# Moving the attention output weight out of the packed constants into its own SBUF tensor, with matching load counts and a wait before the second phase

A Trainium2 kernel in raw Bass, reviewed for correctness before it was run.

## The reference

~~~python
import numpy as np
import jax
import jax.numpy as jnp
def _softmax(x, axis=-1):
    return jax.nn.softmax(x, axis=axis)
def _gelu(x):
    return jax.nn.gelu(x, approximate=True)
def _silu(x):
    return jax.nn.silu(x)
def _sigmoid(x):
    return jax.nn.sigmoid(x)
def _layernorm(x, axis=-1, eps=1e-05):
    m = jnp.mean(x, axis=axis, keepdims=True)
    v = jnp.var(x, axis=axis, keepdims=True)
    return (x - m) / jnp.sqrt(v + eps)
def _scatter_add(tgt, idx, src, axis=0):
    return tgt.at[idx].add(src)
def _segment_sum(src, seg, n):
    return jax.ops.segment_sum(src, seg, n)
kernel_name = 'mk_early_fusion_d1_tok_img768_r4_2a2ab4'
def setup_inputs(seed: int=0):
    np.random.seed(seed)
    _w = jnp.asarray
    def _rec_inputs():
        import jax
        import jax.numpy as jnp
        _rk = jax.random.key(seed)
        x = -0.00016672 + 0.999947 * jax.random.normal(jax.random.fold_in(_rk, 1), (32, 3, 96, 96), jnp.float32)
        txt = -0.0020558 + 1.41328 * jax.random.normal(jax.random.fold_in(_rk, 2), (32, 128, 192), jnp.float32)
        return (x, txt)
    x, txt = _rec_inputs()
    def _L0_tok_setup():
        import jax, jax.numpy as jnp
        import numpy as np
        B, C, H, W = (64, 3, 96, 96)
        P = 16
        NH, NW = (H // P, W // P)
        N = NH * NW
        PATCH_DIM = C * P * P
        DIM = 192
        def _layernorm(x, g, b, eps=1e-05):
            mu = jnp.mean(x, axis=-1, keepdims=True)
            var = jnp.var(x, axis=-1, keepdims=True)
            return (x - mu) * jax.lax.rsqrt(var + eps) * g + b
        key = jax.random.key(seed)
        ks = jax.random.split(key, 8)
        img = jax.random.normal(ks[0], (B, C, H, W), dtype=jnp.float32)
        ln1_g = jnp.ones((PATCH_DIM,), jnp.float32)
        ln1_b = jnp.zeros((PATCH_DIM,), jnp.float32)
        W_lin = jax.random.normal(ks[1], (PATCH_DIM, DIM), jnp.float32) / np.sqrt(PATCH_DIM)
        b_lin = jnp.zeros((DIM,), jnp.float32)
        ln2_g = jnp.ones((DIM,), jnp.float32)
        ln2_b = jnp.zeros((DIM,), jnp.float32)
        pos_embedding = jax.random.normal(ks[2], (1, N + 1, DIM), jnp.float32)
        cls_token = jax.random.normal(ks[3], (1, 1, DIM), jnp.float32)
        return {'img': img, 'ln1_g': ln1_g, 'ln1_b': ln1_b, 'W_lin': W_lin, 'b_lin': b_lin, 'ln2_g': ln2_g, 'ln2_b': ln2_b, 'pos_embedding': pos_embedding, 'cls_token': cls_token}
    _L0_tok_all = _L0_tok_setup()
    _L0_tok_in = {k: v for k, v in _L0_tok_all.items() if k in ('ln1_g', 'ln1_b', 'W_lin', 'b_lin', 'ln2_g', 'ln2_b', 'pos_embedding', 'cls_token')}
    del _L0_tok_all
    def _L0_attn_setup():
        import jax, jax.numpy as jnp
        import numpy as np
        import math
        B, S, D = (4, 1024, 192)
        key = jax.random.key(seed)
        ks = jax.random.split(key, 7)
        sc = 0.02
        return {'x': jax.random.normal(ks[0], (B, S, D), dtype=jnp.float32), 'Wq': jax.random.normal(ks[1], (D, D), dtype=jnp.float32) * sc, 'bq': jax.random.normal(ks[2], (D,), dtype=jnp.float32) * sc, 'Wk': jax.random.normal(ks[3], (D, D), dtype=jnp.float32) * sc, 'bk': jax.random.normal(ks[4], (D,), dtype=jnp.float32) * sc, 'Wv': jax.random.normal(ks[5], (D, D), dtype=jnp.float32) * sc, 'bv': jax.random.normal(ks[6], (D,), dtype=jnp.float32) * sc}
    _L0_attn_all = _L0_attn_setup()
    _L0_attn_in = {k: v for k, v in _L0_attn_all.items() if k in ('Wq', 'bq', 'Wk', 'bk', 'Wv', 'bv')}
    del _L0_attn_all
    def _L0_ffn_setup():
        import jax, jax.numpy as jnp
        import numpy as np
        E = 192
        H = 12
        D = E // H
        HID = 768
        NEXP = 4
        TOPK = 2
        EPS = 1e-05
        def _ln(x, g, b):
            m = jnp.mean(x, axis=-1, keepdims=True)
            v = jnp.mean(jnp.square(x - m), axis=-1, keepdims=True)
            return (x - m) * jax.lax.rsqrt(v + EPS) * g + b
        key = jax.random.key(seed)
        ks = jax.random.split(key, 10)
        s = 0.02
        return {'x': jax.random.normal(ks[0], (8, 256, E), jnp.float32), 'ln1_g': jnp.ones((E,), jnp.float32), 'ln1_b': jnp.zeros((E,), jnp.float32), 'in_w': jax.random.normal(ks[1], (3 * E, E), jnp.float32) * s, 'in_b': jnp.zeros((3 * E,), jnp.float32), 'out_w': jax.random.normal(ks[2], (E, E), jnp.float32) * s, 'out_b': jnp.zeros((E,), jnp.float32), 'mlp_w1': jax.random.normal(ks[3], (E, HID), jnp.float32) * s, 'mlp_b1': jnp.zeros((HID,), jnp.float32), 'mlp_w2': jax.random.normal(ks[4], (HID, E), jnp.float32) * s, 'mlp_b2': jnp.zeros((E,), jnp.float32), 'ln2_g': jnp.ones((E,), jnp.float32), 'ln2_b': jnp.zeros((E,), jnp.float32), 'gate_w': jax.random.normal(ks[5], (NEXP, E), jnp.float32) * s, 'gate_b': jnp.zeros((NEXP,), jnp.float32), 'exp_w1': jax.random.normal(ks[6], (NEXP, E, HID), jnp.float32) * s, 'exp_b1': jnp.zeros((NEXP, HID), jnp.float32), 'exp_w2': jax.random.normal(ks[7], (NEXP, HID, E), jnp.float32) * s, 'exp_b2': jnp.zeros((NEXP, E), jnp.float32)}
    _L0_ffn_all = _L0_ffn_setup()
    _L0_ffn_in = {k: v for k, v in _L0_ffn_all.items() if k in ('ln1_g', 'ln1_b', 'in_w', 'in_b', 'out_w', 'out_b', 'mlp_w1', 'mlp_b1', 'mlp_w2', 'mlp_b2', 'ln2_g', 'ln2_b', 'gate_w', 'gate_b', 'exp_w1', 'exp_b1', 'exp_w2', 'exp_b2')}
    del _L0_ffn_all
    return {'x': x, 'txt': txt, 'L0_tok_ln1_g': _L0_tok_in['ln1_g'], 'L0_tok_ln1_b': _L0_tok_in['ln1_b'], 'L0_tok_W_lin': _L0_tok_in['W_lin'], 'L0_tok_b_lin': _L0_tok_in['b_lin'], 'L0_tok_ln2_g': _L0_tok_in['ln2_g'], 'L0_tok_ln2_b': _L0_tok_in['ln2_b'], 'L0_tok_pos_embedding': _L0_tok_in['pos_embedding'], 'L0_tok_cls_token': _L0_tok_in['cls_token'], 'L0_attn_Wq': _L0_attn_in['Wq'], 'L0_attn_bq': _L0_attn_in['bq'], 'L0_attn_Wk': _L0_attn_in['Wk'], 'L0_attn_bk': _L0_attn_in['bk'], 'L0_attn_Wv': _L0_attn_in['Wv'], 'L0_attn_bv': _L0_attn_in['bv'], 'L0_ffn_ln1_g': _L0_ffn_in['ln1_g'], 'L0_ffn_ln1_b': _L0_ffn_in['ln1_b'], 'L0_ffn_in_w': _L0_ffn_in['in_w'], 'L0_ffn_in_b': _L0_ffn_in['in_b'], 'L0_ffn_out_w': _L0_ffn_in['out_w'], 'L0_ffn_out_b': _L0_ffn_in['out_b'], 'L0_ffn_mlp_w1': _L0_ffn_in['mlp_w1'], 'L0_ffn_mlp_b1': _L0_ffn_in['mlp_b1'], 'L0_ffn_mlp_w2': _L0_ffn_in['mlp_w2'], 'L0_ffn_mlp_b2': _L0_ffn_in['mlp_b2'], 'L0_ffn_ln2_g': _L0_ffn_in['ln2_g'], 'L0_ffn_ln2_b': _L0_ffn_in['ln2_b'], 'L0_ffn_gate_w': _L0_ffn_in['gate_w'], 'L0_ffn_gate_b': _L0_ffn_in['gate_b'], 'L0_ffn_exp_w1': _L0_ffn_in['exp_w1'], 'L0_ffn_exp_b1': _L0_ffn_in['exp_b1'], 'L0_ffn_exp_w2': _L0_ffn_in['exp_w2'], 'L0_ffn_exp_b2': _L0_ffn_in['exp_b2']}
def reference(x, txt, L0_tok_ln1_g, L0_tok_ln1_b, L0_tok_W_lin, L0_tok_b_lin, L0_tok_ln2_g, L0_tok_ln2_b, L0_tok_pos_embedding, L0_tok_cls_token, L0_attn_Wq, L0_attn_bq, L0_attn_Wk, L0_attn_bk, L0_attn_Wv, L0_attn_bv, L0_ffn_ln1_g, L0_ffn_ln1_b, L0_ffn_in_w, L0_ffn_in_b, L0_ffn_out_w, L0_ffn_out_b, L0_ffn_mlp_w1, L0_ffn_mlp_b1, L0_ffn_mlp_w2, L0_ffn_mlp_b2, L0_ffn_ln2_g, L0_ffn_ln2_b, L0_ffn_gate_w, L0_ffn_gate_b, L0_ffn_exp_w1, L0_ffn_exp_b1, L0_ffn_exp_w2, L0_ffn_exp_b2):
    import jax
    import jax.numpy as jnp
    def _L0_tok_ref(img, ln1_g, ln1_b, W_lin, b_lin, ln2_g, ln2_b, pos_embedding, cls_token):
        import jax, jax.numpy as jnp
        import numpy as np
        B, C, H, W = (64, 3, 96, 96)
        P = 16
        NH, NW = (H // P, W // P)
        N = NH * NW
        PATCH_DIM = C * P * P
        DIM = 192
        def _layernorm(x, g, b, eps=1e-05):
            mu = jnp.mean(x, axis=-1, keepdims=True)
            var = jnp.var(x, axis=-1, keepdims=True)
            return (x - mu) * jax.lax.rsqrt(var + eps) * g + b
        b = img.shape[0]
        x = img.reshape(b, C, NH, P, NW, P)
        x = jnp.transpose(x, (0, 2, 4, 3, 5, 1))
        x = x.reshape(b, N, PATCH_DIM)
        x = _layernorm(x, ln1_g, ln1_b)
        x = jnp.einsum('bnp,pd->bnd', x, W_lin) + b_lin
        x = _layernorm(x, ln2_g, ln2_b)
        cls = jnp.broadcast_to(cls_token, (b, 1, DIM))
        x = jnp.concatenate([cls, x], axis=1)
        x = x + pos_embedding[:, :N + 1]
        return x
    def _L0_attn_ref(x, Wq, bq, Wk, bk, Wv, bv):
        import jax, jax.numpy as jnp
        import numpy as np
        import math
        B, S, D = (4, 1024, 192)
        q = jnp.einsum('bsd,ed->bse', x, Wq) + bq
        k = jnp.einsum('bsd,ed->bse', x, Wk) + bk
        v = jnp.einsum('bsd,ed->bse', x, Wv) + bv
        scale = 1.0 / math.sqrt(x.shape[-1])
        scores = jnp.einsum('bsd,btd->bst', q, k) * scale
        return jnp.einsum('bst,btd->bsd', scores, v)
    def _L0_ffn_ref(x, ln1_g, ln1_b, in_w, in_b, out_w, out_b, mlp_w1, mlp_b1, mlp_w2, mlp_b2, ln2_g, ln2_b, gate_w, gate_b, exp_w1, exp_b1, exp_w2, exp_b2):
        import jax, jax.numpy as jnp
        import numpy as np
        E = 192
        H = 12
        D = E // H
        HID = 768
        NEXP = 4
        TOPK = 2
        EPS = 1e-05
        def _ln(x, g, b):
            m = jnp.mean(x, axis=-1, keepdims=True)
            v = jnp.mean(jnp.square(x - m), axis=-1, keepdims=True)
            return (x - m) * jax.lax.rsqrt(v + EPS) * g + b
        B, N, _ = x.shape
        h = _ln(x, ln1_g, ln1_b)
        qkv = h @ in_w.T + in_b
        q, k, v = jnp.split(qkv, 3, axis=-1)
        q = q.reshape(B, N, H, D)
        k = k.reshape(B, N, H, D)
        v = v.reshape(B, N, H, D)
        scores = jnp.einsum('bqhd,bkhd->bhqk', q, k) / jnp.sqrt(jnp.float32(D))
        attn = jax.nn.softmax(scores, axis=-1)
        ctx = jnp.einsum('bhqk,bkhd->bqhd', attn, v).reshape(B, N, E)
        x = x + ctx @ out_w.T + out_b
        x = x + jax.nn.gelu(x @ mlp_w1 + mlp_b1, approximate=False) @ mlp_w2 + mlp_b2
        xm = _ln(x, ln2_g, ln2_b)
        logits = xm @ gate_w.T + gate_b
        topv, topi = jax.lax.top_k(logits, TOPK)
        gates = jax.nn.softmax(topv, axis=-1)
        onehot = jax.nn.one_hot(topi, NEXP, dtype=x.dtype)
        comb = jnp.einsum('bnk,bnke->bne', gates, onehot)
        moe_out = jnp.zeros_like(x)
        for e in range(NEXP):
            he = jax.nn.gelu(xm @ exp_w1[e] + exp_b1[e], approximate=False)
            oe = he @ exp_w2[e] + exp_b2[e]
            moe_out = moe_out + comb[..., e:e + 1] * oe
        return x + moe_out
    h = _L0_tok_ref(x, L0_tok_ln1_g, L0_tok_ln1_b, L0_tok_W_lin, L0_tok_b_lin, L0_tok_ln2_g, L0_tok_ln2_b, L0_tok_pos_embedding, L0_tok_cls_token)
    h = jnp.concatenate([h, txt], axis=1)
    h = h + _L0_attn_ref(_layernorm(h, axis=-1), L0_attn_Wq, L0_attn_bq, L0_attn_Wk, L0_attn_bk, L0_attn_Wv, L0_attn_bv)
    h = h + _L0_ffn_ref(_layernorm(h, axis=-1), L0_ffn_ln1_g, L0_ffn_ln1_b, L0_ffn_in_w, L0_ffn_in_b, L0_ffn_out_w, L0_ffn_out_b, L0_ffn_mlp_w1, L0_ffn_mlp_b1, L0_ffn_mlp_w2, L0_ffn_mlp_b2, L0_ffn_ln2_g, L0_ffn_ln2_b, L0_ffn_gate_w, L0_ffn_gate_b, L0_ffn_exp_w1, L0_ffn_exp_b1, L0_ffn_exp_w2, L0_ffn_exp_b2)
    return h
_drawn_inputs = setup_inputs
def setup_inputs(seed=0):
    import zlib
    import numpy as np
    out = dict(_drawn_inputs(seed))
    spreads = {'L0_tok_ln1_g': (1.0, 0.2),
     'L0_tok_ln1_b': (0.0, 0.269),
     'L0_tok_b_lin': (0.0, 0.1),
     'L0_tok_ln2_g': (1.0, 0.2),
     'L0_tok_ln2_b': (0.0, 0.1),
     'L0_ffn_ln1_g': (1.0, 0.6),
     'L0_ffn_ln1_b': (0.0, 0.8),
     'L0_ffn_in_b': (0.0, 0.682),
     'L0_ffn_out_b': (0.0, 0.445),
     'L0_ffn_mlp_b1': (0.0, 0.549),
     'L0_ffn_mlp_b2': (0.0, 0.398),
     'L0_ffn_ln2_g': (1.0, 0.6),
     'L0_ffn_ln2_b': (0.0, 0.8),
     'L0_ffn_gate_b': (0.0, 0.412),
     'L0_ffn_exp_b1': (0.0, 0.8),
     'L0_ffn_exp_b2': (0.0, 0.289)}
    factors = {'L0_attn_bq': 2.724,
     'L0_attn_bk': 2.902,
     'L0_attn_bv': 2.884,
     'L0_ffn_in_w': 8.0,
     'L0_ffn_out_w': 4.411,
     'L0_ffn_exp_w1': 2.723}
    for name, (base, spread) in spreads.items():
        noise = np.random.default_rng([zlib.crc32(name.encode()), seed]).standard_normal(out[name].shape)
        drawn = base * np.exp(spread * noise) if base else spread * noise
        out[name] = jnp.asarray(drawn.astype(out[name].dtype))
    for name, factor in factors.items():
        out[name] = (out[name] * factor).astype(out[name].dtype)
    return out
~~~

## The kernel before

This version read memory that it had not written, or went out of bounds:

~~~text
RuntimeError: Attempt to read data for sbuf tensor consts (id: 14) accessed memory that's potentially conflicting with
  - w1r (line 60, 
~~~

Parts that the change does not touch are left out, as marked.

~~~python
from contextlib import ExitStack
import numpy as np
import concourse.bass as bass
from concourse import mybir
F32 = mybir.dt.float32
F32R = mybir.dt.float32r
ALU = mybir.AluOpType
ACT = mybir.ActivationFunctionType
AX_X = mybir.AxisListType.X
P = 128
B = 32
NPATCH = 36
NIMG = NPATCH + 1
NTXT = 128
S = NIMG + NTXT
D = 192
DA = D + 1
PD = 768
HID = 768
NH = 12
HD = D // NH
NE = 4
NF = NE + 1
PAIRS = B // 2
KP = PD // P
KH = HID // P
KD = (128, 64)
KA = (128, 65)
EPS = 1e-5
TB = 120
TG = 4
GT = TB * TG
GROUPS = B * S // GT
assert GROUPS * GT == B * S
PXW = NTXT + 64 + S
TILE_OF = (0, 2, 1)
HEAD_SCALE = float(HD) ** -0.5
CONST_COLS = (("wlin", (KP, D)), ("lnp_g", (KP,)), ("lnp_b", (KP,)), ("wqa", (2, DA)), ("wka", (2, DA)),
              ("wqk", (2, 6, NH // 3, 32)), ("wv", (2, D)), ("fg", (2,)), ("fb", (2,)),
              ("lin_bias", (D,)), ("g2m", (D,)), ("b2m", (D,)), ("clsb", (D,)), ("qkb", (6,)), ("vb", (D,)), ("wva", (2, D)),
              ("ow", (2, D)), ("ob", (D,)))
CONST_W = sum(int(np.prod(shape)) for _, shape in CONST_COLS)
class Steps:
    def __init__(self, sem, eng):
        self.sem, self.eng, self.base, self.k = sem, eng, 0, 0
    def at(self, base):
        self.base, self.k = base, 0
    def link(self, ins):
        self.k += 1
        ins.then_inc(self.sem, 1)
        self.eng.wait_ge(self.sem, self.base + self.k)
    def link_aggregate(self, ins, pad):
        self.link(ins)
        self.eng.memset(pad, 0.0)
def build_program(nc, a, out):
    ctx = ExitStack()
    def sem(name):
        return ctx.enter_context(nc.semaphore(name))
    def sb(stack, name, shape, dt=F32):
        return stack.enter_context(nc.sbuf_tensor(name, shape, dt))
    h1d = nc.dram_tensor("h1_scratch", [B, S, D], F32, kind="Internal").ap()
    x1d = nc.dram_tensor("x1_scratch", [B, S, D], F32, kind="Internal").ap()
    PS = ctx.enter_context(nc.psum_tensor("PS", [P, 8, 512], F32))
    ident = sb(ctx, "ident", [P, P])
    eps_half = sb(ctx, "minus_half", [P, 8])
    pad = sb(ctx, "pad", [P, 1])
    b1c = sb(ctx, "b1c", [P, NF, KH])
    g2c = sb(ctx, "g2c", [P, 2])
    b2c = sb(ctx, "b2c", [P, 2])
    gwf = sb(ctx, "gwf", [P, 2, NE])
    gbb = sb(ctx, "gbb", [P, NE])
    one = ExitStack()
    consts = sb(one, "consts", [P, CONST_W])
    runs, at = {}, 0
    for name, shape in CONST_COLS:
        n = int(np.prod(shape))
        runs[name] = consts[:, at:at + n]
        at += n
    wlin = runs["wlin"].rearrange("p (k d) -> p k d", k=KP)
    wqk = runs["wqk"].rearrange("p (k m j e) -> p k m j e", k=2, m=6, j=NH // 3)
    wqa, wka, wv, wva, ow = (runs[name].rearrange("p (k d) -> p k d", k=2) for name in ("wqa", "wka", "wv", "wva", "ow"))
    lnp_g, lnp_b, fg, fb = (runs[name] for name in ("lnp_g", "lnp_b", "fg", "fb"))
    lin_bias, g2m, b2m, clsb, qkb, vb, ob = (runs[name] for name in ("lin_bias", "g2m", "b2m", "clsb", "qkb", "vb", "ob"))
    AT = sb(one, "AT", [P, 2, DA])
    XP = sb(one, "XP", [P, PD])
    XN = sb(one, "XN", [P, PD])
    XNT = sb(one, "XNT", [P, KP, P])
    Y = sb(one, "Y", [P, D])
    Y2 = sb(one, "Y2", [P, D])
    H = sb(one, "H", [P, 3, D])
    XA = sb(one, "XA", [P, 3, DA])
    XAT = sb(one, "XAT", [P, 2, 2, D])
    GS = sb(one, "GS", [P, 2, 2, DA])
    T1 = sb(one, "T1", [P, 2, 2, D])
    PM = sb(one, "PM", [P, 2, 2, D])
    U = sb(one, "U", [P, 3, D])
    Z = sb(one, "Z", [P, 3, D])
    ZT = sb(one, "ZT", [P, 2, 2, D])
    UB = sb(one, "UB", [P, 3, D])
    parity = sb(one, "parity", [P, 2])
    qb = sb(one, "qb", [P, 3, 2])
    Q = sb(one, "Q", [P, 3, 2, 2, D])
    K = sb(one, "K", [P, 3, 2, D])
    VX = sb(one, "VX", [P, 2, 2, NH, 32])
    PX = sb(one, "PX", [P, 2, 3, PXW])
    CT = sb(one, "CT", [P, 3, 3 * P])
    rec = sb(one, "rec", [P, 3, NH])
    CN = sb(one, "CN", [P, 3, D])
    CNT = sb(one, "CNT", [P, 2, 3 * P])
    st = sb(one, "st", [P, 5, 3, 6])
    mv = sb(one, "mv", [P, 5, 3, 2])
    ve = sb(one, "ve", [P, 5, 3])
    rs = sb(one, "rs", [P, 5, 3])
    mx = sb(one, "mx", [P, 6, 6])
    nb = sb(one, "nb", [P, 6, 6])
    setup = ExitStack()
    lnp_rep = sb(setup, "lnp_rep", [P, KP, P])
    fb_rep = sb(setup, "fb_rep", [P, 2, P])
    vbT = sb(setup, "vbT", [P, 2, P])
    setup.close()
    PT = sb(one, "PT", [P, 6, 3, 2 * D])
    H1 = sb(one, "H1", [P, 3, D])
    X1 = sb(one, "X1", [P, 3, D])
    rb2 = sb(one, "rb2", [1, NF, D])
    rw1 = sb(one, "rw1", [P, NF, 2, HID])
    rw2 = sb(one, "rw2", [P, NF, KH, D])
    one.close()
    two = ctx
    w1r = sb(two, "w1r", [P, NF, 4, HID], F32R)
    w2r = sb(two, "w2r", [P, NF, KH, 2 * D], F32R)
    b2r = sb(two, "b2r", [33, NF, D], F32R)
    ones33 = sb(two, "ones33", [33, TB], F32R)
    onesf = sb(two, "onesf", [33, TB])
    gwr = sb(two, "gwr", [P, 4, NE], F32R)
    tri = sb(two, "tri", [P, NE, NE])
    X = sb(two, "X", [TB, TG, D])
    HH = sb(two, "HH", [TB, TG, D])
    ACC = sb(two, "ACC", [TB, TG, D])
    X2 = sb(two, "X2", [TB, TG, D])
    Z2 = sb(two, "Z2", [TB, TG, D])
    XH = sb(two, "XH", [P, 2, GT], F32R)
    XL = sb(two, "XL", [P, 2, GT], F32R)
    XS = sb(two, "XS", [P, 2, GT], F32R)
    ZF = sb(two, "ZF", [P, 2, GT])
    GF = sb(two, "GF", [P, 3, GT])
    GH = sb(two, "GH", [P, 2, KH, GT], F32R)
    GL = sb(two, "GL", [P, 2, KH, GT], F32R)
    st2 = sb(two, "st2", [TB, TG, 6])
    mv2 = sb(two, "mv2", [TB, TG, 2])
    ve2 = sb(two, "ve2", [TB, TG])
    rs2 = sb(two, "rs2", [TB, TG])
    lg = sb(two, "lg", [TB, TG, NE])
    gtm = sb(two, "gtm", [TB, TG, NE, NE])
    eqm = sb(two, "eqm", [TB, TG, NE, NE])
    rank = sb(two, "rank", [TB, TG, NE])
    top = sb(two, "top", [TB, TG])
    ldf = sb(two, "ldf", [TB, TG, NE])
    lex = sb(two, "lex", [TB, TG, NE])
    gex = sb(two, "gex", [TB, TG, NE])
    den = sb(two, "den", [TB, TG])
    comb = sb(two, "comb", [TB, TG, NE])
    euler = sb(two, "euler", [TB, TG, NE])
    const_in = sem("const_in")
    ident_ready = sem("ident_ready")
    zeroed = sem("zeroed")
# ... lines 166 to 204 left out
    ctxT2_ready = sem("ctxT2_ready")
    ctx_ps = sem("ctx_ps")
    ctx_ready = sem("ctx_ready")
    cnT_ps = sem("cnT_ps")
    cnT_ready = sem("cnT_ready")
    proj_ps = sem("proj_ps")
    x1_ready = sem("x1_ready")
    x1_stored = sem("x1_stored")
    phase_done = sem("phase_done")
    raw_in = [sem(f"raw_in{f}") for f in range(NF)]
    vec_in = sem("vec_in")
    w1hi_ready = sem("w1hi_ready")
    w1lo_ready = sem("w1lo_ready")
    w2hi_ready = sem("w2hi_ready")
    w2lo_ready = sem("w2lo_ready")
    x_in = sem("x_in")
    hh_in = sem("hh_in")
    actT_ps = sem("actT_ps")
    actT_hi = sem("actT_hi")
    actT_ready = sem("actT_ready")
    gate_ps = sem("gate_ps")
    ldiff_ready = sem("ldiff_ready")
    lexp_ready = sem("lexp_ready")
    up_ps = sem("up_ps")
    gelu_ready = sem("gelu_ready")
    high_ready = sem("high_ready")
    hid_ready = sem("hid_ready")
    down_ps = sem("down_ps")
    down_read = sem("down_read")
    var2_ready = sem("var2_ready")
    rstd2_ready = sem("rstd2_ready")
    z2_ready = sem("z2_ready")
    acc_init = sem("acc_init")
    out_ready = sem("out_ready")
    out_stored = sem("out_stored")
    def probT_views(g):
        u, c = g // 3, g % 3
        t, half = TILE_OF[u // 2], u % 2
        src = PS[:, 4 + g % 2, 0:3 * P]
        dst = PT[:, 3 * half + c, :, :]
        if t < 2:
            return dst[:, :, D * t:D * t + P], src.rearrange("p (h q) -> p h q", h=3)
        return dst.rearrange("p h (b q) -> p h b q", b=2)[:, :, :, P:D], src.rearrange("p (h b q) -> p h b q", h=3, b=2)
    UPS = NF * KH
    DOWNS = NF * TG
    HALF = (range(KH // 2), range(KH // 2, KH))
    def order(more):
        return (1, 0, 2, 3, 4) if more else (1, 2, 3, 4)
    def high_by_act(slot, m):
        return slot == 0
    def place(slot, more):
        return order(more).index(slot) % 2
    block = ctx.enter_context(nc.Block())
    NCONST = 2
    NVEC = 14
    def bc(ap, n):
        return ap.rearrange("(o d) -> o d", o=1).to_broadcast([n, ap.shape[-1]])
    @block.sync
    def _(sp):
        sp.wait_ge(zeroed, 1)
        def load_pair(i):
            for b in range(2):
                sp.dma_start(XP[64 * b + 1:64 * b + NIMG, :],
                             a["patches"][bass.ds(2 * i + b, 1)].rearrange("o n d -> (o n) d")).then_inc(patches_in, 16)
            sp.dma_start(H[:, 0:2, :], a["txt"][bass.ds(2 * i, 2)].rearrange("b p d -> p b d")).then_inc(txt_in, 16)
        half = sum(int(np.prod(shape)) for _, shape in CONST_COLS[:7])
        for run in (slice(0, half), slice(half, CONST_W)):
            sp.dma_start(consts[:, run], a["attn_const"][:, run]).then_inc(const_in, 16)
        load_pair(0)
        def store_tile(i, src, dst, done):
            sp.dma_start(dst[bass.ds(2 * i, 2), NIMG:S, :].rearrange("b p d -> p b d"), src[:, 0:2, :]).then_inc(done, 16)
            for b in range(2):
                sp.dma_start(dst[bass.ds(2 * i + b, 1), 0:NIMG, :].rearrange("o n d -> (o n) d"),
                             src[64 * b:64 * b + NIMG, 2, :]).then_inc(done, 16)
        def pair(i, more):
            sp.wait_ge(h1_ready, i + 1)
            store_tile(i, H1, h1d, h1_stored)
            if more:
                load_pair(i + 1)
        def x1_store(i):
            sp.wait_ge(x1_ready, i + 1)
            store_tile(i, X1, x1d, x1_stored)
        pair(0, True)
        nvec = [0]
        def vec(dst, src):
            sp.dma_start(dst, src).then_inc(vec_in, 16)
            nvec[0] += 1
        def load_raw(f):
            s = raw_in[f]
            w1 = a["mlp_w1"] if f == 0 else a["exp_w1"][f - 1]
            w2 = a["mlp_w2"] if f == 0 else a["exp_w2"][f - 1]
            sp.dma_start(rw1[:, f, 0, :], w1[0:P, :]).then_inc(s, 16)
            for r in range(2):
                sp.dma_start(rw1[64 * r:64 * r + 64, f, 1, :], w1[P:D, :]).then_inc(s, 16)
            sp.dma_start(rw2[:, f, :, :], w2.rearrange("(k p) d -> p k d", p=P)).then_inc(s, 16)
        vec(b1c[:, 0, :], a["mlp_b1"])
        vec(b1c[:, 1:NF, :], a["exp_b1"])
        for g, name in ((g2c, "f2_g"), (b2c, "f2_b")):
            vec(g[:, 0:1], a[name][0:P].rearrange("(p o) -> p o", o=1))
            for r in range(2):
                vec(g[64 * r:64 * r + 64, 1:2], a[name][P:D].rearrange("(p o) -> p o", o=1))
        vec(rb2[0:1, 0, :], a["mlp_b2"].rearrange("(o d) -> o d", o=1))
        vec(rb2[0:1, 1:NF, :], a["exp_b2"].rearrange("(o e) d -> o e d", o=1))
        vec(gwf[:, 0, :], a["gate_wT"][0:P, :])
        for r in range(2):
            vec(gwf[64 * r:64 * r + 64, 1, :], a["gate_wT"][P:D, :])
        vec(gbb[:, :], bc(a["gate_b"], P))
        for f in range(NF):
            load_raw(f)
        with sp.Fori(0, PAIRS - 2) as i:
            pair(i + 1, True)
            x1_store(i)
        pair(PAIRS - 1, False)
        x1_store(PAIRS - 2)
        x1_store(PAIRS - 1)
        sp.wait_ge(h1_stored, PAIRS * 48 + 1)
        sp.wait_ge(x1_stored, PAIRS * 48 + 1)
        def rows(t, n):
            return t.rearrange("b s d -> (b s) d")[bass.ds(n * GT, GT), :].rearrange("(a p) d -> p a d", p=TB)
        def load_x(n):
            sp.dma_start(X[:, :, :], rows(x1d, n)).then_inc(x_in, 16)
        def load_hh(n):
            sp.dma_start(HH[:, :, :], rows(h1d, n)).then_inc(hh_in, 16)
        def group(n, x_load, hh_load):
            if hh_load:
                sp.wait_ge(acc_init, n + 1)
                load_hh(n + 1)
            if x_load:
                sp.wait_ge(var2_ready, n + 2)
                load_x(n + 2)
            sp.wait_ge(out_ready, n + 1)
            sp.dma_start(rows(out, n), ACC[:, :, :]).then_inc(out_stored, 16)
        load_x(0)
        load_hh(0)
        sp.wait_ge(var2_ready, 1)
        load_x(1)
        with sp.Fori(0, GROUPS - 2) as n:
            group(n, True, True)
        group(GROUPS - 2, False, True)
        group(GROUPS - 1, False, False)
        sp.wait_ge(out_stored, GROUPS * 16 + 1)
        assert nvec[0] == NVEC, nvec
    @block.gpsimd
    def _(pool):
# ... lines 349 to 363 left out
        def pre(j, x1_before):
# ... lines 365 to 369 left out
            for t in range(3):
                last = nc.gpsimd.tensor_tensor(UB[:, t, :], U[:, t, :], ob[:, :], ALU.add)
            last.then_inc(ub_ready, 1)
        pre(0, None)
# ... lines 374 to 398 left out
    def _(act):
        def copy(dst, src, scale=1.0):
            return nc.scalar.activation(dst, src, ACT.Copy, scale=scale)
        act.wait_ge(setup_ps, 1)
        copy(AT[:, 0, :], PS[:, 0, 0:DA], float(D) ** -0.5)
        copy(AT[0:65, 1, :], PS[0:65, 0, DA:2 * DA], float(D) ** -0.5).then_inc(setup_act, 1)
        act.wait_ge(setup_ps, 4)
        copy(vbT[:, 0, :], PS[:, 5, 0:P])
        copy(vbT[0:64, 1, :], PS[0:64, 5, P:2 * P]).then_inc(setup_act, 1)
        def transposed(dst, bank, rows, ready):
            copy(dst[:, 0, :, :], PS[:, bank, 0:2 * D].rearrange("p (b c) -> p b c", b=2))
            copy(dst[0:rows, 1, :, :], PS[0:rows, bank + 1, 0:2 * D].rearrange("p (b c) -> p b c", b=2)).then_inc(ready, 1)
        def exps(i, u):
            act.wait_ge(max_ready, i * 6 + u + 1)
            if u >= 2:
                act.wait_ge(probT_ps, i * 18 + 3 * (u - 2) + 3)
            for c in range(3):
                for r in range(2):
# ... lines 417 to 420 left out
        def probsT(i, *gs):
            for g in gs:
                act.wait_ge(probT_ps, i * 18 + g + 1)
                copy(*probT_views(g)).then_inc(probT_act_ready, 1)
        def xnT(j):
            act.wait_ge(xnT_ps, j + 1)
            copy(XNT[:, 0:4, :], PS[:, 6, :].rearrange("p (k c) -> p k c", k=4))
            copy(XNT[:, 4:6, :], PS[:, 7, 0:2 * P].rearrange("p (k c) -> p k c", k=2)).then_inc(xnT_ready, 1)
        def xaT(j):
            act.wait_ge(xaT_ps, j + 1)
            transposed(XAT, 6, 65, xaT_ready)
        def lin_mat(j, step):
            dst, w = ((GS, DA), (T1, D), (PM, D))[step]
            for b in range(2):
                act.wait_ge(lin_mat_ps, j * 6 + 2 * step + b + 1)
                copy(dst[:, b, 0, 0:w], PS[:, 6 + b, 0:w])
                copy(dst[0:65, b, 1, 0:w], PS[0:65, 6 + b, w:2 * w]).then_inc(lin_mat_ready, 1)
        def zT(j):
            act.wait_ge(zT_ps, j + 1)
            transposed(ZT, 6, 64, zT_ready)
        def qk(j, ms):
            for m in ms:
                act.wait_ge(qk_ps, j * 6 + m + 1)
                src = PS[:, 6 + m % 2, 0:2 * D].rearrange("p (b c) -> p b c", b=2)
                if m % 2 == 0:
# ... lines 446 to 451 left out
        def contextsT(i, b):
            act.wait_ge(ctxT_ps, i * 2 + b + 1)
            src = PS[:, 2 * b, 0:2 * D].rearrange("p (c q) -> p c q", c=2)
            copy(CT[:, 0:2, P * b:P * b + P], src[:, :, 0:P])
            copy(CT[:, 0:2, 2 * P + 64 * b:2 * P + 64 * b + 64], src[:, :, P:D]).then_inc(ctxT_ready, 1)
        def normedT(i):
            act.wait_ge(cnT_ps, i + 1)
            copy(CNT[:, 0, :], PS[:, 0, 0:3 * P])
            copy(CNT[0:64, 1, :], PS[0:64, 1, 0:3 * P]).then_inc(cnT_ready, 1)
        def w1_high(f):
            if f == 0:
                act.wait_ge(v_ready, PAIRS)
                act.wait_ge(ub_ready, PAIRS)
            act.wait_ge(raw_in[f], 64)
            for k in range(2):
                last = copy(w1r[:, f, 2 * k, :], rw1[:, f, k, :])
# ... lines 468 to 487 left out
            pre or w1_high(2)
            pre and lin_mat(j, 1)
            pre and lin_mat(j, 2)
            core and exps(i, 5)
            core and probsT(i, 13)
            core and contextsT(i, 0)
            core and probsT(i, 15, 17)
            core and contextsT(i, 1)
            pre or w1_high(3)
            pre and zT(j)
            pre and qk(j, (0, 1))
            core and normedT(i)
            pre and qk(j, (2, 3, 4, 5))
        body(None, 0)
        with act.Fori(0, PAIRS - 1) as i:
            body(i, i + 1)
        body(PAIRS - 1, None)
        act.wait_ge(x1_ready, PAIRS)
        nc.scalar.activation(ones33[:, :], ident[0:33, 0:TB], ACT.Copy, scale=0.0, bias=1.0).then_inc(phase_done, 1)
        act.wait_ge(phase_done, 3)
        w2_high(0)
        w1_high(NF - 1)
        for f in range(1, NF):
            w2_high(f)
        def split_high(n, which):
            act.wait_ge(actT_ps, n * 2 + which + 1)
            if which == 0:
                copy(XH[:, which, :], PS[:, 0, 0:GT])
                copy(XS[0:64, which, :], PS[0:64, 1, 0:GT]).then_inc(actT_hi, 1)
                return
            for k, high in ((0, XH[:, which, :]), (1, XS[0:64, which, :])):
                for to in (ZF[0:KD[k], k, :], high):
                    last = nc.scalar.activation(to, PS[0:KD[k], k, 0:GT], ACT.Identity,
                                                bias=b2c[0:KD[k], k:k + 1], scale=g2c[0:KD[k], k:k + 1])
            last.then_inc(actT_hi, 1)
        def gelus(base, slot, at, ms=range(KH)):
            for m in ms:
                act.wait_ge(up_ps, base + m + 1)
                act.wait_ge(hid_ready, base + m + 1)
                nc.scalar.activation(GF[:, m % 3, :], PS[:, 2 + m % 2, 0:GT], ACT.Gelu,
                                     bias=b1c[:, slot, m:m + 1], scale=1.0).then_inc(gelu_ready, 1)
                if high_by_act(slot, m):
                    act.wait_ge(gelu_ready, base + m + 1 + 2)
                    copy(GH[:, at, m, :], GF[:, m % 3, :]).then_inc(high_ready, 1)
        def group(n, more):
            gelus(n * UPS + KH, 1, 0, HALF[0])
            if more:
                split_high(n + 1, 0)
            gelus(n * UPS + KH, 1, 0, HALF[1])
            for turn, slot in list(enumerate(order(more)))[1:]:
                gelus(n * UPS + KH + turn * KH, slot, turn % 2)
            if more:
                split_high(n + 1, 1)
        split_high(0, 0)
        gelus(0, 0, 0)
        split_high(0, 1)
        with act.Fori(0, GROUPS - 1) as n:
            group(n, True)
        group(GROUPS - 1, False)
    @block.vector
    def _(dve):
        steps = Steps(dve_step, dve)
        tt, ts, cp = nc.vector.tensor_tensor, nc.vector.tensor_scalar, nc.vector.tensor_copy
        stt = nc.vector.scalar_tensor_tensor
        for j in range(4):
            for r in range(2):
                last = nc.vector.memset(parity[32 * j:32 * j + 32, r:r + 1], float(j % 2 == r))
        steps.link(last)
        dve.wait_ge(const_in, NCONST * 16)
        cp(lnp_rep[:, :, :], lnp_b[:, :].unsqueeze(2).to_broadcast([P, KP, P]))
        cp(fb_rep[:, 0, :], fb[:, 0:1].to_broadcast([P, P]))
        cp(fb_rep[0:64, 1, :], fb[0:64, 1:2].to_broadcast([64, P])).then_inc(setup_dve, 1)
        tt(b2m[:, :], b2m[:, :], clsb[:, :], ALU.add)
        dve.wait_ge(setup_ps, 3)
        tt(lin_bias[:, :], lin_bias[:, :], PS[:, 2, 0:D], ALU.add)
        tt(qkb[:, :], qkb[:, :], PS[:, 3, 0:6], ALU.add)
        tt(vb[:, :], vb[:, :], PS[:, 4, 0:D], ALU.add).then_inc(setup_dve, 1)
        for k in range(KP):
            ts(wlin[:, k, :], wlin[:, k, :], lnp_g[:, k:k + 1], None, ALU.mult)
        for k in range(2):
            r = KD[k]
            ts(wqk[0:r, k, :, :, :], wqk[0:r, k, :, :, :], fg[0:r, k:k + 1], None, ALU.mult)
            ts(wv[0:r, k, :], wv[0:r, k, :], fg[0:r, k:k + 1], None, ALU.mult)
        dve.wait_ge(setup_ps, 5)
        steps.link(tt(ob[:, :], ob[:, :], PS[:, 6, 0:D], ALU.add))
        dve.wait_ge(pool_step, 4)
        tt(qb[:, :, :], qkb[:, :].rearrange("p (c w) -> p c w", w=2)[:, :, 0:1].to_broadcast([P, 3, 2]),
           parity[:, :].unsqueeze(1).to_broadcast([P, 3, 2]), ALU.mult)
        nc.vector.memset(mx[:, 0, 0:1], 0.0).then_inc(h1_stored, 1)
        nc.vector.memset(mx[:, 0, 1:2], 0.0).then_inc(x1_stored, 1)
        nc.vector.memset(mx[:, 0, 2:3], 0.0).then_inc(attn_const_ready, 1)
        setup_steps = steps.k
        def stats(j, k, src, n, wide=False):
            for t in range(2 if wide else n):
                last = nc.vector.bn_stats(st[:, k - 1, t, :], src(t))
            steps.link_aggregate(last, pad[:, 0:1])
            for t in range(n):
                last = nc.vector.bn_aggr(mv[:, k - 1, t, :], st[:, k - 1, 0:2, :] if wide else st[:, k - 1, t, :])
            steps.link(last)
            ts(ve[:, k - 1, 0:n], mv[:, k - 1, 0:n, 1], EPS, None, ALU.add).then_inc(var_ready, 1)
        def normed(j, k, src, dst, n):
            dve.wait_ge(rstd_ready, j * 5 + k)
            for t in range(n):
                last = ts(dst(t), src(t), mv[:, k - 1, t, 0:1], rs[:, k - 1, t:t + 1], ALU.subtract, ALU.mult)
            return last
        def patch_stats(j):
            dve.wait_ge(patches_in, j * 32 + 32)
# ... lines 595 to 664 left out
        def w2_low(f):
            dve.wait_ge(w2hi_ready, f + 1)
            tt(w2r[:, f, :, D:2 * D], rw2[:, f, :, :], w2r[:, f, :, 0:D].bitcast(F32), ALU.subtract).then_inc(w2lo_ready, 1)
        def body(i, j):
            core, pre = i is not None, j is not None
# ... lines 670 to 702 left out
        N_STEPS = 22
# ... lines 704 to 840 left out
    def _(pe):
        def mm(o, l, r, start=True, stop=True):
            return nc.tensor.matmul(o, l, r, start=start, stop=stop)
        def tr(o, x, rows=P):
            return nc.tensor.transpose(o, x, ident[0:rows, 0:rows])
        pe.wait_ge(const_in, NCONST * 16)
        pe.wait_ge(ident_ready, 2)
        for m in range(2):
            for k in range(2):
                last = mm(PS[0:KA[m], 0, m * DA:(m + 1) * DA], wka[0:KD[k], k, P * m:P * m + KA[m]], wqa[0:KD[k], k, :], k == 0, k == 1)
        last.then_inc(setup_ps, 1)
        pe.wait_ge(setup_dve, 1)
# ... lines 853 to 855 left out
        for m in range(6):
            for k in range(2):
                mm(PS[:, 3, m:m + 1], wqk[0:KD[k], k, m, :, :], fb[0:KD[k], k:k + 1], k == 0, k == 1)
        for k in range(2):
            last = mm(PS[:, 4, 0:D], fb_rep[0:KD[k], k, :], wv[0:KD[k], k, :], k == 0, k == 1)
        last.then_inc(setup_ps, 1)
        pe.wait_ge(setup_dve, 2)
# ... lines 863 to 865 left out
        for k in range(2):
            last = mm(PS[:, 6, 0:D], vbT[0:KD[k], k, :], ow[0:KD[k], k, :], k == 0, k == 1)
        last.then_inc(setup_ps, 1)
        pe.wait_ge(attn_const_ready, 1)
        def transpose_set(x, bank, rows, ps):
            for k in range(2):
                w = rows[k]
                o = PS[0:w, bank + k, 0:2 * D].rearrange("p (b c) -> p b c", b=2)
                for b in range(2):
# ... lines 875 to 877 left out
        def scores(i, u):
# ... lines 879 to 883 left out
            for c in range(3):
                for r in range(2):
                    rows = slice(64 * (u % 2), 64 * (u % 2) + 64)
                    bank, col = 2 * (u % 2) + r, c * S
                    q, k = Q[rows, c, r, :, :], K[rows, c, :, :]
                    spans = ((0, 0, S),) if r == 0 else ((0, P, NIMG), (NIMG, 0, NTXT))
                    for at, key, n in spans:
# ... lines 891 to 932 left out
        def lin_product(j, step):
            for b in range(2):
                pe.wait_ge(lin_mat_ready, j * 6 + 2 * step + b + 1)
                for m in range(2):
                    for k in range(2):
                        l = (GS[0:KA[k], b, k, P * m:P * m + KA[m]], AT[0:KA[k], k, P * m:P * m + KA[m]])[step]
                        r = (wva[0:KA[k], k, :], T1[0:KA[k], b, k, :])[step]
                        last = mm(PS[0:KA[m], 6 + b, m * D:(m + 1) * D], l, r, k == 0, k == 1)
                last.then_inc(lin_mat_ps, 1)
# ... lines 942 to 950 left out
        def z_T(j):
            pe.wait_ge(z_ready, j + 1)
            transpose_set(Z, 6, KD, zT_ps)
        def queries_keys(j, ms):
            for m in ms:
# ... lines 956 to 959 left out
                for k in range(2):
                    last = mm(PS[:, 6 + m % 2, 0:2 * D], wqk[0:KD[k], k, m, :, :], ZT[0:KD[k], k, :, :], k == 0, k == 1)
                last.then_inc(qk_ps, 1)
        def values(j):
            pe.wait_ge(qk_ready, j * 6 + 6)
            for b in range(2):
                for k in range(2):
                    mm(PS[:, 6, b * D:(b + 1) * D], ZT[0:KD[k], k, b, 0:P], wv[0:KD[k], k, :], k == 0, k == 1)
                for k in range(2):
                    last = mm(PS[0:NIMG, 7, b * D:(b + 1) * D], ZT[0:KD[k], k, b, P:P + NIMG], wv[0:KD[k], k, :], k == 0, k == 1)
            last.then_inc(v_ps, 1)
        def contexts_T(i, b):
# ... lines 972 to 975 left out
            for c in range(3):
                bank, col = (2 * b, c * D) if c < 2 else (1, b * D)
                for k in range(2):
                    for j in range(4):
                        half, r = j // 2, j % 2
                        rows = slice(0, P) if k == 0 else slice(64 * r, 64 * r + NIMG)
                        last = mm(PS[32 * j:32 * j + 32, bank, col:col + D], VX[rows, k, b, 4 * c + j, :],
                                  PT[rows, 3 * half + c, r if k == 0 else 2, D * b:D * b + D], k == 0, k == 1)
            last.then_inc(ctxT_ps, 1)
        def contexts(i):
# ... lines 986 to 991 left out
        def normed_T(i):
            for t in range(3):
                pe.wait_ge(ctx_ready, i * 3 + t + 1)
                for k in range(2):
                    last = tr(PS[0:KD[k], k, P * t:P * t + P], CN[:, t, P * k:P * k + KD[k]])
            last.then_inc(cnT_ps, 1)
        def project(i):
            pe.wait_ge(cnT_ready, i + 1)
            for t in range(3):
                o = PS[:, 2, t * D:(t + 1) * D] if t < 2 else PS[:, 3, 0:D]
                for k in range(2):
                    last = mm(o, CNT[0:KD[k], k, P * t:P * t + P], ow[0:KD[k], k, :], k == 0, k == 1)
            last.then_inc(proj_ps, 1)
        def body(i, j):
# ... lines 1006 to 1042 left out
        def transpose_group(x, ps):
            for t in range(TG):
                for k in range(2):
                    last = tr(PS[0:KD[k], k, TB * t:TB * t + TB], x[:, t, P * k:P * k + KD[k]], TB)
            last.then_inc(ps, 1)
        def up(base, slot, ms=range(KH)):
# ... lines 1049 to 1090 left out
            up(up_base(1), 1, HALF[1])
            for before, slot in zip(seq, seq[1:]):
                if more and slot == 0:
                    pe.wait_ge(actT_ready, n * 2 + 3)
                up(up_base(slot), slot)
                if more and slot == NF - 1:
                    pe.wait_ge(z2_ready, n + 2)
                    transpose_group(Z2, actT_ps)
                down(down_base(before), up_base(before), before, place(before, more))
            down(down_base(NF - 1), up_base(NF - 1), NF - 1, place(NF - 1, more))
        pe.wait_ge(phase_done, 3)
        pe.wait_ge(x_in, 16)
        transpose_group(X, actT_ps)
        pe.wait_ge(w1lo_ready, NF)
        pe.wait_ge(w2lo_ready, NF)
        pe.wait_ge(out_stored, 1)
        pe.wait_ge(actT_ready, 1)
        up(0, 0)
        down(0, 0, 0, 0)
        pe.wait_ge(z2_ready, 1)
        transpose_group(Z2, actT_ps)
        with pe.Fori(0, GROUPS - 1) as n:
            group(n, True)
        group(GROUPS - 1, False)
    ctx.close()
_RENAMED = {
    "txt": "txt", "lnp_g": "L0_tok_ln1_g", "lnp_b": "L0_tok_ln1_b", "W_lin": "L0_tok_W_lin", "b_lin": "L0_tok_b_lin",
    "ln2_g": "L0_tok_ln2_g", "ln2_b": "L0_tok_ln2_b", "pos": "L0_tok_pos_embedding", "cls": "L0_tok_cls_token",
    "Wq": "L0_attn_Wq", "bq": "L0_attn_bq", "Wk": "L0_attn_Wk", "bk": "L0_attn_bk", "bv": "L0_attn_bv",
    "f1_g": "L0_ffn_ln1_g", "f1_b": "L0_ffn_ln1_b", "in_b": "L0_ffn_in_b", "out_b": "L0_ffn_out_b",
    "mlp_w1": "L0_ffn_mlp_w1", "mlp_b1": "L0_ffn_mlp_b1", "mlp_w2": "L0_ffn_mlp_w2", "mlp_b2": "L0_ffn_mlp_b2",
    "f2_g": "L0_ffn_ln2_g", "f2_b": "L0_ffn_ln2_b", "gate_b": "L0_ffn_gate_b",
    "exp_w1": "L0_ffn_exp_w1", "exp_b1": "L0_ffn_exp_b1", "exp_w2": "L0_ffn_exp_w2", "exp_b2": "L0_ffn_exp_b2",
}
_TRANSPOSED = {"WvT": "L0_attn_Wv", "in_wT": "L0_ffn_in_w", "out_wT": "L0_ffn_out_w", "gate_wT": "L0_ffn_gate_w"}
def attention_constants(np_, v):
    f = np_.zeros
    c = {name: f((128,) + shape, np_.float32) for name, shape in CONST_COLS}
    c["wlin"][:] = v["W_lin"].reshape(KP, 128, D).transpose(1, 0, 2)
    c["lnp_g"][:], c["lnp_b"][:] = v["lnp_g"], v["lnp_b"]
    for name, source in (("lin_bias", v["b_lin"]), ("vb", v["in_b"][2 * D:3 * D]), ("ob", v["out_b"])):
        c[name][:] = source
    for b in range(2):
        c["g2m"][64 * b + 1:64 * b + NIMG] = v["ln2_g"]
        c["b2m"][64 * b:64 * b + NIMG] = v["pos"][0, 0:NIMG]
        c["clsb"][64 * b + 1:64 * b + NIMG] = v["ln2_b"]
        c["clsb"][64 * b] = v["cls"].reshape(-1)
    for k in range(2):
        rows, n = slice(128 * k, 128 * k + KD[k]), KD[k]
        for name, w, bias in (("wqa", "Wq", "bq"), ("wka", "Wk", "bk")):
            c[name][0:n, k, 0:D], c[name][0:n, k, D] = v[w][rows], v[bias][rows]
        c["wva"][0:n, k] = v["WvT"][rows]
        c["wv"][0:n, k] = v["in_wT"][rows, 2 * D:3 * D]
        c["ow"][0:n, k] = v["out_wT"][rows]
        c["fg"][0:n, k], c["fb"][0:n, k] = v["f1_g"][rows], v["f1_b"][rows]
        for which in range(2):
            c["wqk"][0:n, k, which::2, :, 0:HD] = v["in_wT"][rows, which * D:(which + 1) * D].reshape(n, 3, 4, HD)
    c["wva"][64, 1] = v["bv"]
    for j in range(4):
        c["qkb"][32 * j:32 * j + HD] = v["qk_b"][j]
    return np_.ascontiguousarray(np_.concatenate([c[name].reshape(128, -1) for name, _ in CONST_COLS], axis=1))
def kernel(**inputs):
    import numpy as _np
    import concourse.bacc as _bacc
    from concourse import mybir as _mybir
    from concourse.bass_utils import run_bass_kernel_spmd as _run
    nc = _bacc.Bacc("TRN2", target_bir_lowering=False, num_devices=1)
    laid = {name: _np.ascontiguousarray(inputs[source]) for name, source in _RENAMED.items()}
    laid |= {name: _np.ascontiguousarray(_np.asarray(inputs[source]).T) for name, source in _TRANSPOSED.items()}
    for name in ("lnp_g", "lnp_b", "mlp_b1"):
        laid[name] = _np.ascontiguousarray(laid[name].reshape(-1, 128).T)
    laid["exp_b1"] = _np.ascontiguousarray(laid["exp_b1"].reshape(4, -1, 128).transpose(2, 0, 1))
    laid["qk_b"] = _np.ascontiguousarray(laid["in_b"][0:384].reshape(2, 3, 4, 16).transpose(2, 3, 1, 0)).reshape(4, 16, 6)
    x = _np.asarray(inputs["x"]).reshape(32, 3, 6, 16, 6, 16)
    laid["patches"] = _np.ascontiguousarray(x.transpose(0, 2, 4, 3, 5, 1)).reshape(32, 36, 768)
    laid["attn_const"] = attention_constants(_np, laid)
    for name in ("lnp_g", "lnp_b", "W_lin", "b_lin", "ln2_g", "ln2_b", "pos", "cls", "Wq", "bq", "Wk", "bk", "bv", "f1_g", "f1_b",
                 "in_b", "out_b", "WvT", "in_wT", "out_wT", "qk_b"):
        del laid[name]
    arrays, args = {}, {}
    for name, v in laid.items():
        arrays[f"in_{name}"] = v
        args[name] = nc.dram_tensor(f"in_{name}", v.shape, _mybir.dt.from_np(v.dtype), kind="ExternalInput").ap()
    out = nc.dram_tensor("out", (32, 165, 192), _mybir.dt.from_np(_np.dtype("float32")), kind="ExternalOutput").ap()
    build_program(nc, args, out)
    r = _run(nc, [arrays], core_ids=[0])
    return r.results[0]["out"]
~~~

## The change

The second-phase weight buffer `w1r` reuses first-phase memory and is filled during the last pair, while the projection still needs the output weight `ow`. The change takes `ow` out of the packed `consts` run, gives it a tensor of its own behind `CT`, and loads it with two DMAs straight from `out_wT`. `NCONST` rises to cover those two loads. The Scalar engine also waits for the first low-part `w2` split before it writes the first second-phase activations.

~~~diff
--- before.py
+++ after.py
@@ -37,9 +37,9 @@
 HEAD_SCALE = float(HD) ** -0.5
 CONST_COLS = (("wlin", (KP, D)), ("lnp_g", (KP,)), ("lnp_b", (KP,)), ("wqa", (2, DA)), ("wka", (2, DA)),
               ("wqk", (2, 6, NH // 3, 32)), ("wv", (2, D)), ("fg", (2,)), ("fb", (2,)),
               ("lin_bias", (D,)), ("g2m", (D,)), ("b2m", (D,)), ("clsb", (D,)), ("qkb", (6,)), ("vb", (D,)), ("wva", (2, D)),
-              ("ow", (2, D)), ("ob", (D,)))
+              ("ob", (D,)))
 CONST_W = sum(int(np.prod(shape)) for _, shape in CONST_COLS)
 class Steps:
     def __init__(self, sem, eng):
         self.sem, self.eng, self.base, self.k = sem, eng, 0, 0
@@ -77,9 +77,9 @@
         runs[name] = consts[:, at:at + n]
         at += n
     wlin = runs["wlin"].rearrange("p (k d) -> p k d", k=KP)
     wqk = runs["wqk"].rearrange("p (k m j e) -> p k m j e", k=2, m=6, j=NH // 3)
-    wqa, wka, wv, wva, ow = (runs[name].rearrange("p (k d) -> p k d", k=2) for name in ("wqa", "wka", "wv", "wva", "ow"))
+    wqa, wka, wv, wva = (runs[name].rearrange("p (k d) -> p k d", k=2) for name in ("wqa", "wka", "wv", "wva"))
     lnp_g, lnp_b, fg, fb = (runs[name] for name in ("lnp_g", "lnp_b", "fg", "fb"))
     lin_bias, g2m, b2m, clsb, qkb, vb, ob = (runs[name] for name in ("lin_bias", "g2m", "b2m", "clsb", "qkb", "vb", "ob"))
     AT = sb(one, "AT", [P, 2, DA])
     XP = sb(one, "XP", [P, PD])
@@ -103,8 +103,9 @@
     K = sb(one, "K", [P, 3, 2, D])
     VX = sb(one, "VX", [P, 2, 2, NH, 32])
     PX = sb(one, "PX", [P, 2, 3, PXW])
     CT = sb(one, "CT", [P, 3, 3 * P])
+    ow = sb(one, "ow", [P, 2, D])
     rec = sb(one, "rec", [P, 3, NH])
     CN = sb(one, "CN", [P, 3, D])
     CNT = sb(one, "CNT", [P, 2, 3 * P])
     st = sb(one, "st", [P, 5, 3, 6])
@@ -254,9 +255,9 @@
         return slot == 0
     def place(slot, more):
         return order(more).index(slot) % 2
     block = ctx.enter_context(nc.Block())
-    NCONST = 2
+    NCONST = 4
     NVEC = 14
     def bc(ap, n):
         return ap.rearrange("(o d) -> o d", o=1).to_broadcast([n, ap.shape[-1]])
     @block.sync
@@ -269,8 +270,10 @@
             sp.dma_start(H[:, 0:2, :], a["txt"][bass.ds(2 * i, 2)].rearrange("b p d -> p b d")).then_inc(txt_in, 16)
         half = sum(int(np.prod(shape)) for _, shape in CONST_COLS[:7])
         for run in (slice(0, half), slice(half, CONST_W)):
             sp.dma_start(consts[:, run], a["attn_const"][:, run]).then_inc(const_in, 16)
+        for k in range(2):
+            sp.dma_start(ow[0:KD[k], k, :], a["out_wT"][P * k:P * k + KD[k], :]).then_inc(const_in, 16)
         load_pair(0)
         def store_tile(i, src, dst, done):
             sp.dma_start(dst[bass.ds(2 * i, 2), NIMG:S, :].rearrange("b p d -> p b d"), src[:, 0:2, :]).then_inc(done, 16)
             for b in range(2):
@@ -537,8 +540,9 @@
             for turn, slot in list(enumerate(order(more)))[1:]:
                 gelus(n * UPS + KH + turn * KH, slot, turn % 2)
             if more:
                 split_high(n + 1, 1)
+        act.wait_ge(w2lo_ready, 1)
         split_high(0, 0)
         gelus(0, 0, 0)
         split_high(0, 1)
         with act.Fori(0, GROUPS - 1) as n:
@@ -1140,9 +1144,8 @@
         for name, w, bias in (("wqa", "Wq", "bq"), ("wka", "Wk", "bk")):
             c[name][0:n, k, 0:D], c[name][0:n, k, D] = v[w][rows], v[bias][rows]
         c["wva"][0:n, k] = v["WvT"][rows]
         c["wv"][0:n, k] = v["in_wT"][rows, 2 * D:3 * D]
-        c["ow"][0:n, k] = v["out_wT"][rows]
         c["fg"][0:n, k], c["fb"][0:n, k] = v["f1_g"][rows], v["f1_b"][rows]
         for which in range(2):
             c["wqk"][0:n, k, which::2, :, 0:HD] = v["in_wT"][rows, which * D:(which + 1) * D].reshape(n, 3, 4, HD)
     c["wva"][64, 1] = v["bv"]
@@ -1164,9 +1167,9 @@
     x = _np.asarray(inputs["x"]).reshape(32, 3, 6, 16, 6, 16)
     laid["patches"] = _np.ascontiguousarray(x.transpose(0, 2, 4, 3, 5, 1)).reshape(32, 36, 768)
     laid["attn_const"] = attention_constants(_np, laid)
     for name in ("lnp_g", "lnp_b", "W_lin", "b_lin", "ln2_g", "ln2_b", "pos", "cls", "Wq", "bq", "Wk", "bk", "bv", "f1_g", "f1_b",
-                 "in_b", "out_b", "WvT", "in_wT", "out_wT", "qk_b"):
+                 "in_b", "out_b", "WvT", "in_wT", "qk_b"):
         del laid[name]
     arrays, args = {}, {}
     for name, v in laid.items():
         arrays[f"in_{name}"] = v
~~~

## The check

The check is the build for the chip, then a run in the instruction-level simulator with its race detector on. The run must end, and the outputs must be finite and agree with the reference within bounds. The ways it can end:

A. it passes
B. a data race: two accesses to the same memory (SBUF, PSUM or DRAM) that nothing orders, a PSUM bank conflict among them
C. a semaphore race: a wait that different increments can meet, or an increment or clear that is not ordered with a wait and can change what the wait sees
D. deadlock or hang: instructions wait on each other for ever, whether the build finds the cycle, the simulator stops, or the run times out
E. NaN or inf turns up in an output or on the way
F. wrong values: finite, but they differ from the reference by more than the check allows
G. a read of memory that was never written or still holds another tile's data, or an access out of bounds
H. the build refuses the kernel: no space, an operand or instruction that the hardware rules do not allow, or a check of the builder such as low-precision accumulation
I. the chip stops the program with an error

## The review, before the run

**Layout (fp32 words per partition, from the start of `one`).** Without `ow`, `CONST_W` is 5402.
- `AT` starts at 5402, `PM` is 11939–12707, `UB` 14627–15203, `Q` 15211–17515, `CT` 22345–23497, `ow` 23497–23881.
- From `rec` on, nothing moves apart from possible padding: `PT` 25483–32395, `rb2` 33547–34507, `rw1` from 34507, `rw2` 42187–47947.
- In the second phase, `w1r` is 0–15360 (3072 per `f`) and `w2r` is 15360–26880 (2304 per `f`).

**The reported fault.** Old `ow` lay at 5210–5594, inside `w1r[:, 1]`, which is written in the last body before `project` reads it. New `ow` lies in `w2r[:, 3]` (22272–24576). `w2_high` runs only after `act.wait_ge(x1_ready, PAIRS)` and `phase_done` 3, and the last `project` feeds `x1_ready` through `proj_ps`. Closed.

**Other reads in the last body.** `w1_high(0..3)` covers 0–12288: consts through most of `PM`.
- Apart from `wv`, which `values` reads ahead of `v_ready`, the visible uses of these tensors belong to the setup or the pre half. `w1_high(0)` waits for `v_ready` and `ub_ready` at `PAIRS`.
- `ob` stays in consts; its visible running use is the Pool add that makes `UB`, covered by `ub_ready`.
- `PM` is newly under `f=3`. Its read precedes `z_T`, `queries_keys` and `values`, hence `v_ready`.

**Tensors that slid by 384 words.** `Q` now overlaps the last 149 words of `w1r`, in `f=4`. `UB` also lies wholly in `f=4`. `w1_high(NF - 1)` is issued after `phase_done` 3, when scores and x1 are finished. Safe.

**Load counts.** There are two `consts` DMAs and two `ow` DMAs on `const_in`, 64 in total. Vector and PE wait for `NCONST * 16` = 64. The DMA engines page of the Trainium skill says only the full count proves that the data landed, and the wait asks for the full sum. Hidden Pool waits presumably use the same name.

**Shapes and host side.** `out_wT` is 192×192; rows 0:128 and 128:192 fill `ow[0:128, 0]` and `ow[0:64, 1]`. Both visible matmuls read `ow[0:KD[k], k, :]`, so the unwritten rows 64–127 of k=1 are not touched. `out_wT` is no longer deleted, so `a["out_wT"]` exists. The packer drops the column in `CONST_COLS` and the assignment together. `CONST_COLS[:7]` is unaffected.

**New wait.** `split_high(0, 0)` writes `XS[0:64, 0]` at 33872–34352, which overlaps `rb2` on partition 0. `actT_ps` 1 alone does not order that write after the bias split. `w2lo_ready` 1 orders it if the bias read precedes `w2_low(0)` on Vector.
- Deadlock: all `w1_high` and `w2_high` work precedes the wait, so `w2_low(0)` has its inputs. It would hang only if Vector awaited `actT_hi` before `w2_low(0)`.
- This is the least trusted place, because those Vector lines are not shown.

**Rest of the reuse.**
- `XS[:, 1]`, `ZF`, `GF`, `GH` and `GL` overlie `rw1` and `rw2`. They follow `up`, which PE issues after `w1lo_ready` and `w2lo_ready` reach `NF`.
- `XH[:, 0]` over `H1` follows `actT_ps`, which follows `x_in`. SP issues that load after waiting for both stored counts.
- `X` and `HH` over `PT` follow the same SP waits.

**Space.** `one` ends near 47950 words and `two` near 49050; with about 180 shared words this is roughly 193 KiB. The SBUF page of the Trainium skill gives about 208 KiB usable.

**PSUM and numerics.** No bank use or arithmetic changes; `ow` holds the same fp32 values.

Chances: A 0.64, B 0.12, C 0.02, D 0.06, E 0.01, F 0.04, G 0.08, H 0.02, I 0.01.

Forecast: A

## The result

The version passed the check.

## Why

The pass fits a placement argument. Offsets below are fp32 words per partition, counted from the start of `one` with no padding assumed.

**The output weight.** The earlier version stopped on a read of `consts` conflicting with `w1r`.
- With `ow` packed, it sat at 5210–5594, inside `w1r[:, 1]` (3072–6144).
- `w1_high(0)` to `w1_high(3)` run in the Scalar engine's last body, `body(PAIRS - 1, None)`. Inside `w1_high` the waits shown are on `v_ready`, `ub_ready` and `raw_in`. It copies to runs 0 and 2 of each `f` (`w1r[:, f, 2 * k, :]`), so `w1_high(1)` writes 4608–5376, over the first 166 words of the old `ow`. In that same pair `project` still reads `ow[0:KD[k], k, :]`.
- The new `ow = sb(one, "ow", [P, 2, D])` follows `CT` and lies at 23497–23881, inside `w2r[:, 3]`. `w2_high` comes after `act.wait_ge(x1_ready, PAIRS)` and `act.wait_ge(phase_done, 3)`.
- Declaring `ow` next to `AT`, at about 5402, would have left it under `w1r[:, 1]`, in run 3 (5376–6144), which `w1_high` does not write; the writer of that run is in lines left out (not run).

**Tensors that slid down.** Removing 384 words from `consts` moves everything between it and `CT`.
- `PM` goes from 12323 to 11939, so its first 349 words now lie under `f=3`, in run 3 (11520–12288). `w1_high` does not write that run; its writer is in lines left out. `z_T`, `queries_keys` and `values` follow one another before `v_ready`. The lines that read `PM` are left out; its place ahead of `z_ready` is inferred.
- The start of `Q` now lies in `f=4` (12288–15360). `w1_high(NF - 1)` comes after `phase_done` 3 and writes runs 0 and 2 of it. `Q` starts in run 3, whose writer is in lines left out.
- `ob` stays in `consts` and is read by Pool when it builds `UB`. `act.wait_ge(ub_ready, PAIRS)` covers that.

**Load counts.** Two `consts` DMAs and two `ow` DMAs add 16 each, 64 in all, and `NCONST * 16` is 64. With `NCONST` left at 2, a count of 32 would no longer prove that `ow` had landed before the setup matmul with `vbT` (not run).

**Rows without data.** The old packed column was zero in rows 64–127 of `k=1`. The new tensor leaves them unwritten. Both matmuls shown slice `0:KD[k]`, so neither reads the NaN fill. A full `0:P` slice would have read it (not run).

**The new wait.** `split_high(0, 0)` writes `XS[0:64, 0]` at 33872–34352, over `rb2` (33547–34507) on partition 0.
- PE issues `transpose_group(X, actT_ps)` before it waits for `w1lo_ready` and `w2lo_ready` at `NF`. This write is therefore not behind those waits, unlike `XS[:, 1]`, `ZF`, `GF` and `GH`.
- `act.wait_ge(w2lo_ready, 1)` puts it behind `w2_low(0)` on Vector.
- `w2_high(0)` stands earlier in Scalar's code, so `w2_low(0)` can get its input; Vector's order is left out, but the run ended, so the wait was met.

**Not settled.** The overlap of `XS` with `rb2` was already there, and the earlier run stopped on another fault. No run shown has the move without the wait, so whether the wait was needed is open. Which engine reads `rb2`, and where, is in lines left out. The tool message is cut off and does not name the reading instruction.

## On a chip

No run on a chip is shown, so timing and the chip's own numerical results stay open. The DMA engines page of the Trainium skill supports waiting for the full sum of 64 before `ow` is used; the rest of the ordering rests on the code and the simulator's race detector.

## The review in hindsight

The forecast was right. The deciding step was the address map: it placed the new `ow` in `w2r[:, 3]`, then looked at tensors that slid by 384 words (`PM`, `UB`, `Q`), and noticed "`PM` is newly under `f=3`" rather than stopping at the reported fault. It also offered a reason for the extra wait, not confirmed because the reader of `rb2` is left out: "`actT_ps` 1 alone does not order that write after the bias split".

The map was too coarse in one place. `w1_high(0..3)` does not write all of 0–12288: it skips runs 1 and 3 of each `f`. `PM` has 349 of its 768 words below 12288, not "most of" them, and all of those lie in a skipped run.

The list of reused memory has gaps. `ones33`, at 27840–27960, lies over `PT` and is written by Scalar before `phase_done` 3. The list of reused memory does not mention it. The line just above that write, `act.wait_ge(x1_ready, PAIRS)`, closes it, because `contexts_T` reads `PT` ahead of the projection that x1 needs. `b2r`, `onesf`, `gwr`, `tri`, `ACC`, `X2`, `Z2` and `XL` are not in the list either; their first writes are in lines left out.

The deadlock remark "would hang only if Vector awaited `actT_hi` before `w2_low(0)`" is a little narrow: any Vector wait there on later Scalar work would do the same. The conclusion does not depend on it.

## What to carry to other kernels

When a tensor leaves a packed buffer whose memory is reused by a later phase, recompute the offsets of everything declared after it, because neighbours can slide under a buffer that is written earlier. For each overlap, find the last read and the last write of the old tensor, and the wait that stands before the first new write. When a load is split into more DMAs on one semaphore, raise the awaited total to the full sum, and check that no matmul reads rows the old packing had filled with zeros.
